# A change to a kernel

A Trainium2 kernel in raw Bass. Each change is traced through the code before it is run; then its result is given, and at the end why.

## The inputs

The reference program's inputs, by name, type and shape:

~~~text
L0_attn_x: float32 [4, 2048, 256]
L0_attn_Wq: float32 [256, 256]
L0_attn_Wk: float32 [256, 256]
L0_attn_Wv: float32 [256, 256]
L0_attn_Wb: float32 [16, 256]
L0_attn_Wo: float32 [256, 256]
L0_attn_conv_q: float32 [256, 4]
L0_attn_conv_k: float32 [256, 4]
L0_attn_conv_v: float32 [256, 4]
L0_attn_o_norm_w: float32 [16]
L0_ffn_gate_w: float32 [32, 256]
L0_ffn_gate_bias: float32 [32]
L0_ffn_expert_gate: float32 [32, 128, 256]
L0_ffn_expert_up: float32 [32, 128, 256]
L0_ffn_expert_down: float32 [32, 256, 128]
L0_ffn_shared_gate: float32 [256, 256]
L0_ffn_shared_up: float32 [256, 256]
L0_ffn_shared_down: float32 [256, 256]
L1_attn_A_log: float32 [16]
L1_attn_B: float32 [16, 256]
L1_attn_C: float32 [256, 16]
L1_attn_D: float32 [256]
L1_attn_W_delta: float32 [256, 256]
L1_attn_b_delta: float32 [256]
L1_ffn_weight: float32 [256, 256]
L1_ffn_bias: float32 [256]
~~~

## The kernel

This version passes the check below. Parts that the changes do not touch are left out, as marked.

~~~python
import concourse.bass as bass
from concourse import mybir
from contextlib import ExitStack
import itertools
B, D, H, HD = 4, 256, 16, 16
P = 128
G = D // P
TB = 128
CH = 32
NC = TB // CH
N = B * TB
KC = 4
# ... lines 13 to 20 left out
ROW = D + 3 * TOPK
# ... lines 22 to 36 left out
        bank = banks[turn % len(banks)]
# ... lines 38 to 42 left out
        bank, use = self.place[name, i]
# ... lines 44 to 46 left out
        bank, use = self.place[name, i]
# ... lines 48 to 54 left out
    def wait(self, engine, back=0):
# ... lines 56 to 64 left out
def stages(j, NB):
    on = {s: j + ahead for s, ahead in (("A", 2), ("B", 1), ("C", 0), ("P", -1)) if 0 <= j + ahead < NB}
    if "P" in on and on["P"] + 1 in (NB * 11 // 16, NB):
        on["H"] = int(on["P"] + 1 == NB)
    return on
def network_kernel(nc, x, wproj, wo, wdelta, wb_state, wgate, wc_state, wshared, wexp, wquant, sel,
# ... lines 71 to 121 left out
    with ExitStack() as ctx:
# ... lines 123 to 129 left out
        identity = sb("identity", [P, P])
# ... lines 131 to 167 left out
        zeros = sb("zeros", [P, 2 * ROW])
# ... lines 169 to 171 left out
        w_proj = sb1("w_proj", [P, G, 4, D])
# ... lines 173 to 184 left out
        a_c = sb1("a_c", [P, CH, 2 * H])
        tu = sb1("tu", [P, 2, CH, CH])
        tmp = sb1("tmp", [P, 2 * 240])
        tt = sb1("tt", [P, 2, CH, 2 * H])
        pt = sb1("pt", [P, 2, NC, H, CH])
# ... lines 190 to 207 left out
        before = sb1("before", [P, P])
# ... lines 209 to 213 left out
        o_rs = sb1("o_rs", [P, NC * H])
        xT1 = sb1("xT1", [P, G, N])
        stats, mv, std, off = ({ph: sb1(f"{name}_{ph}", [P, NC] + tail) for ph in ("pre", "route")}
# ... lines 217 to 268 left out
        for ph in ("tail", "quant"):
            for room, name, tail in ((stats, "stats", [6]), (mv, "mv", [2]), (std, "std", []), (off, "off", [])):
                room[ph] = sb(f"{name}_{ph}", [P, NC] + tail)
        ps = ctx.enter_context(nc.psum_tensor("ps", [P, 8, 512], F32))
        ST, AP, RU, QP = 3, 4, 6, 7
# ... lines 274 to 281 left out
        s_var, s_ln, s_std, s_off, s_xn = ({ph: sem(f"{name}_{ph}") for ph in PHASES}
# ... lines 283 to 288 left out
        s_wqr = sem("s_wqr")
        s_hist = sem("s_hist")
        s_conv = sem("s_conv")
        s_silu = sem("s_silu")
        s_values = sem("s_values")
        s_sq = sem("s_sq")
        s_n2s = sem("s_n2s")
        s_nln = sem("s_nln")
        s_norm = sem("s_norm")
        s_kn = sem("s_kn")
        s_prod = sem("s_prod")
        s_nq = sem("s_nq")
        s_kne = sem("s_kne")
        s_ap = sem("s_ap")
        s_apf = sem("s_apf")
        s_tt = sem("s_tt")
        s_r = sem("s_r")
        s_qs = sem("s_qs")
        s_kt = sem("s_kt")
        s_bv = sem("s_bv")
        s_oT = sem("s_oT")
        s_rev = sem("s_rev")
        s_tr = sem("s_tr")
        s_uev = sem("s_uev")
        s_ku = sem("s_ku")
        s_pu = sem("s_pu")
        s_sev = sem("s_sev")
        s_oev = sem("s_oev")
        s_osq = sem("s_osq")
        s_ored = sem("s_ored")
        s_oln = sem("s_oln")
        s_orn = sem("s_orn")
        s_on = sem("s_on")
        s_took = sem("s_took")
        s_idx = sem("s_idx")
        s_diag = sem("s_diag")
        s_route = sem("s_route")
        s_x1 = sem("s_x1")
        s_scat = [sem(f"s_scat{n}") for n in range(UNDER)]
        s_dA, s_dB, s_dP, s_dT = (sem(f"s_d{n}") for n in "ABPT")
        s_tabf = sem("s_tabf")
        s_tab = sem("s_tab")
        s_ztab = sem("s_ztab")
        s_zero = sem("s_zero")
        s_ends = [sem(f"s_ends{h}") for h in range(HALVES)]
        s_xt = [sem(f"s_xt{n}") for n in range(NX)]
        s_wr = [sem(f"s_wr{n}") for n in range(NW)]
        s_2s = sem("s_2s")
        s_ys = [sem(f"s_ys{n}") for n in range(NY)]
        s_yg = [sem(f"s_yg{n}") for n in range(NG)]
        s_comb = sem("s_comb")
        s_spi = sem("s_spi")
        s_sp = sem("s_sp")
        s_da = sem("s_da")
        s_hs = sem("s_hs")
        s_store = [sem(f"s_store{n}") for n in range(2)]
        s_d3, s_dq, s_dR = sem("s_d3"), sem("s_dq"), sem("s_dR")
        constants = ((identity[:], ident), (a_log[:], alog),
                     (o_norm[:], onorm), (w_proj[:], wproj), (conv_w[:], convw), (ones_head[:], heads),
                     (w_o[:], wo), (w_gate[:], wgate), (gbias_row[:], gbrow), (lower_tri[:], lower),
                     (w_shared[:], wshared),
                     (ones_mean[:], mean), (b_delta[:], bdelta))
        later = ((qa0.rearrange("p (o d) -> p o d", d=D), wquant), (w_delta[:], wdelta), (w_bs[:], wb_state), (d_diag[:].rearrange("p k d -> p (k d)"), drow))
        later += tuple((w_cs[32 * b:32 * b + 32, :], wc_state[32 * b:32 * b + 32, b * D:(b + 1) * D])
                           for b in range(B))
        later += tuple((bias_row[:, m * D:(m + 1) * D], brow[0:1, :]) for m in range(2))
        ALL_CONST = 16 * len(constants)
        ALL_LATER = 16 * len(later)
        CHUNKS = NC * NB
        SENT = NC * TOPK
        def scattered(engine, n):
            for m in range(UNDER):
                engine.wait_ge(s_scat[m], 16 * ((n + UNDER - 1 - m) // UNDER))
        block = ctx.enter_context(nc.Block())
        def quad(b):
            return slice(32 * b, 32 * b + 32)
        def by_quadrant(dram, sbuf):
            for b in range(B):
                yield dram[b].rearrange("(c t) d -> t c d", t=CH), sbuf[quad(b)]
        @block.tensor
# ... lines 369 to 375 stand in the diff
                    pe.wait_ge(s_xe[bank], use)
                return bank
            def done(last, bank):
                last.then_inc(s_xf[bank], 1)
            banks, tile_banks = (0, 1, 2), TILE_BANKS
            def turn_rows(name, i, src, *gs):
                for g in gs or range(G):
                    bank = into(f"{name}{g}", i)
                    for c in range(NC):
                        last = pe.transpose(ps[:, bank, c * P:(c + 1) * P], src[:, c, g * P:(g + 1) * P],
                                            identity[:])
                    done(last, bank)
            def pairs(i, c):
                pe.wait_ge(s_kne, 2 * (i + 1))
                pe.wait_ge(s_nq, i + 1)
                pe.wait_ge(s_apf, NC * i + c)
                for b in range(B):
                    for e in range(2):
                        for g in range(G):
                            at = slice(b * TB + c * CH, b * TB + (c + 1) * CH)
                            for q in range(4):
                                last = pe.matmul(ps[quad(q), AP + g, b * 128 + e * 64:b * 128 + e * 64 + 64],
                                                 kne[quad(q), e, g, at], nq[quad(q), i % 2, :, g, at],
                                                 start=True, stop=True)
                last.then_inc(s_ap, 1)
            def from_state(j, c):
                n = NC * j + c
                pe.wait_ge(s_nq, j + 1)
                pe.wait_ge(s_sev, n + 1)
                if n:
                    pe.wait_ge(s_uev, n)
                    pe.wait_ge(s_oev, n)
                for kind, bank in ((0, RU), (1, QP)):
                    for g in range(G):
                        for b in range(B):
                            for q in range(4):
                                last = pe.matmul(ps[quad(q), bank, 32 * (4 * g + b):32 * (4 * g + b) + 32],
                                                 nq[quad(q), j % 2, kind, g, b * TB + c * CH:b * TB + (c + 1) * CH],
                                                 s_sb[quad(q), g, b, :], start=kind == 0 or (g == 0 and b == 0),
                                                 stop=kind == 0, skip_group_check=kind == 1)
# ... lines 416 to 421 stand in the diff
                pe.wait_ge(s_tt, 2 * j + c // 2 + 1)
                for u in range(H):
                    for q in range(4):
# ... lines 425 to 430 stand in the diff
                pe.wait_ge(s_uev, n + 1)
                pe.wait_ge(s_kt, j + 1)
                for g in range(G):
                    for b in range(B):
                        for q in range(4):
                            last = pe.matmul(ps[quad(q), ST, 32 * (4 * g + b):32 * (4 * g + b) + 32],
                                             kt[quad(q), j % 2, g, b, c, :],
                                             u_sb[quad(q), 32 * (4 * g + b):32 * (4 * g + b) + 32],
                                             start=False, stop=True, skip_group_check=True)
                last.then_inc(s_ku, 1)
            def to_output(j, c):
                n = NC * j + c
                pe.wait_ge(s_uev, n + 1)
                pe.wait_ge(s_apf, n + 1)
                for u in range(H):
                    for q in range(4):
# ... lines 447 to 452 stand in the diff
                turn_rows("XT", i, xn, g)
            def project(i, *ns):
                for n in ns:
                    w, g = n // G, n % G
                    ring.emptied(pe, "XT0", i)
                    ring.emptied(pe, "XT1", i)
                    bank = into(f"PROJ{n}", i)
                    for k in range(G):
                        last = pe.matmul(ps[:, bank, :], w_proj[:, k, w, g * P:(g + 1) * P], xT[:, k, :],
                                         start=k == 0, stop=k == G - 1)
                    done(last, bank)
            def value_taps(i, g):
                n = 2 * G + g
                bank = into(f"TAP{n}", i)
                ring.emptied(pe, f"PROJ{n}", i)
                for k in range(KC):
                    last = pe.matmul(ps[:, bank, :].rearrange("p (b t) -> p b t", b=B), v_taps[:, g, k, :],
                                     raw[:, n, :, k:k + TB], start=k == 0, stop=k == KC - 1)
                done(last, bank)
            def norms(i, *ns):
                for n in ns:
                    bank = into(f"NORM{n}", i)
                    pe.wait_ge(s_sq, 4 * i + n + 1)
                    done(pe.matmul(ps[:, bank, :], ones_head[:], sq[:, n, :], start=True, stop=True), bank)
            def attention(p, *ms):
                pe.wait_ge(s_oT, p + 1)
                for m in ms:
                    bank = into(f"WO{m}", p)
                    for c in (2 * m, 2 * m + 1):
                        for k in range(G):
                            last = pe.matmul(ps[:, bank, (c % 2) * D:(c % 2 + 1) * D], oT[:, k, c * P:(c + 1) * P],
                                             w_o[:, k, :], start=k == 0, stop=k == G - 1)
                    done(last, bank)
            def route_turn(p, g):
                pe.wait_ge(s_xn["route"], p + 1)
                turn_rows("RT", p, xn_r[:, p % NR, :, 0:D], g)
            def logits(p):
                bank = into("LG", p)
                ring.emptied(pe, "RT0", p)
                ring.emptied(pe, "RT1", p)
                for c in range(NC):
                    for k in range(G):
                        last = pe.matmul(ps[:, bank, c * E:(c + 1) * E], xT1[:, k, c * P:(c + 1) * P],
                                         w_gate[:, k, :], start=k == 0, stop=k == G - 1)
                done(last, bank)
            def shared_up(p, name, part, n):
                ring.emptied(pe, "RT0", p)
                ring.emptied(pe, "RT1", p)
                bank = into(f"{name}{n}", p)
                for k in range(G):
                    at = part * G * EI + k * EI
                    last = pe.matmul(ps[:, bank, :], w_shared[:, n, at:at + EI], xT1[:, k, :],
                                     start=k == 0, stop=k == G - 1)
                done(last, bank)
            def shared_down(p):
                ring.emptied(pe, "SU0", p)
                ring.emptied(pe, "SU1", p)
                for m in range(2):
                    bank = into(f"SD{m}", p)
                    for c in (2 * m, 2 * m + 1):
                        for n in range(SHARED):
                            last = pe.matmul(ps[:, bank, (c % 2) * D:(c % 2 + 1) * D], h_s[:, n, c * P:(c + 1) * P],
                                             w_shared[:, n, 2 * G * EI:], start=n == 0, stop=n == SHARED - 1)
                            if c == 2 * m + 1 and n == SHARED - 1:
                                done(last, bank)
                            yield
            def ranks(p):
                pe.wait_ge(s_took, p + 1)
                bank = into("RK", p)
                pe.matmul(ps[:, bank, 0:NC * E], before[:], took[:].rearrange("p c e -> p (c e)"),
                          start=True, stop=False)
                done(pe.matmul(ps[:, bank, 0:NC * E], ones_all[:], macc[:, 0:NC, :].rearrange("p c e -> p (c e)"),
                               start=False, stop=True), bank)
            def tables(h):
                bank = into("CN", h)
                done(pe.matmul(ps[:, bank, 0:E], ones_all[:], macc[:, NC, :], start=True, stop=True), bank)
                if h:
                    slots(2)
                pe.wait_ge(s_tabf, h + 1)
                bank = into("TB", h)
                done(pe.transpose(ps[0:8, bank, 0:P], tab_f[:].rearrange("p w q -> p (w q)"), identity[:]), bank)
                pe.wait_ge(s_diag, h + 1)
                bank = into("BC", h)
                done(pe.matmul(ps[:, bank, 0:NQ * P], ones_all[:], diag[:].rearrange("p q n -> p (q n)"),
                               start=True, stop=True), bank)
            for j in range(-2, NB):
                on = stages(j, NB)
                a, b_, p = on.get("A"), on.get("B"), on.get("P")
# ... lines 541 to 546 stand in the diff
                for _ in down:
                    pass
                if C:
                    solved(j, 0)
                if Bs:
                    pairs(b_, 1)
                if Ps:
                    attention(p, 0)
                    attention(p, 1)
                if Bs:
                    pairs(b_, 2)
                if C:
                    to_state(j, 0)
                if A:
                    input_turn(a, 0)
                    input_turn(a, 1)
                if Bs:
                    pairs(b_, 3)
                if Ps:
                    route_turn(p, 1)
                if A:
                    project(a, 2)
                if C:
                    to_output(j, 0)
                if A:
                    project(a, 3)
                if C:
                    from_state(j, 1)
                if A:
                    project(a, 0)
                    project(a, 5)
                if Ps:
                    route_turn(p, 0)
                if A:
                    project(a, 1)
                if C:
                    solved(j, 1)
                if Ps:
                    shared_up(p, "SG", 0, 0)
                if C:
                    to_state(j, 1)
                if Ps:
                    shared_up(p, "SU", 1, 0)
                if C:
                    to_output(j, 1)
                if A:
                    value_taps(a, 1)
                    project(a, 7)
                    project(a, 4)
                if Ps:
                    shared_up(p, "SG", 0, 1)
                if C:
                    from_state(j, 2)
                if Ps:
                    logits(p)
                    shared_up(p, "SU", 1, 1)
                if C:
                    solved(j, 2)
                if A:
                    project(a, 6)
                if C:
                    to_state(j, 2)
                    to_output(j, 2)
                if A:
                    value_taps(a, 0)
                    norms(a, 0)
                if C:
                    from_state(j, 3)
                if A:
                    norms(a, 1)
                    norms(a, 3)
                    norms(a, 2)
                if C:
                    solved(j, 3)
# ... lines 621 to 626 stand in the diff
                    tables(on["H"])
            def turn_tile(t):
                pe.wait_ge(s_xt[t % NX], 16 * (t // NX + 1))
                bank = into("T", t)
                for k in range(G):
                    for r in range(parts(t)):
                        last = pe.transpose(ps[:, bank, k * TILE + r * P:k * TILE + (r + 1) * P],
                                            xt[:, t % NX, r, k * P:(k + 1) * P], identity[:])
                done(last, bank)
            def up_tile(t):
                w = weights_of[t]
                pe.wait_ge(s_wr[w % NW], 16 * (w // NW + 1))
                ring.emptied(pe, "T", t)
                bank = into("GU", t)
                wide = parts(t) * P
                for half in range(2):
                    for k in range(G):
                        at = half * G * EI + k * EI
                        last = pe.matmul(ps[:, bank, half * TILE:half * TILE + wide], wr[:, w % NW, at:at + EI],
                                         xT2[:, t % NH, k, 0:wide], start=k == 0, stop=k == G - 1)
                done(last, bank)
            def down_tile(t):
                ring.emptied(pe, "GU", t)
                bank = into("YT", t)
                for r in range(parts(t)):
                    last = pe.matmul(ps[:, bank, r * D:(r + 1) * D], h2[:, t % NH, r * P:(r + 1) * P],
                                     wr[:, weights_of[t] % NW, 2 * G * EI:], start=True, stop=True)
                done(last, bank)
            def slots(n):
                for _ in range(n):
                    t = next(tiles, None)
                    if t is None:
                        return
                    if t < NT:
                        up_tile(t)
                    if t >= LAG:
                        down_tile(t - LAG)
                    if t + LEAD < NT:
                        turn_tile(t + LEAD)
            p = NB - 1
            pe.wait_ge(s_sev, CHUNKS + 1)
            pe.wait_ge(s_apf, CHUNKS)
            pe.wait_ge(s_uev, CHUNKS)
            pe.wait_ge(s_oev, CHUNKS)
            tiles = iter(range(NT + LAG))
            for _ in shared_down(p - 1):
                pass
            for t in range(LEAD):
                turn_tile(t)
            slots(2)
            attention(p, 0)
            attention(p, 1)
            slots(3)
            route_turn(p, 1)
            route_turn(p, 0)
            slots(1)
            shared_up(p, "SG", 0, 0)
            shared_up(p, "SU", 1, 0)
            shared_up(p, "SG", 0, 1)
            logits(p)
            shared_up(p, "SU", 1, 1)
            slots(4)
            ranks(p)
            for _ in shared_down(p):
                pass
            slots(4)
            tables(1)
            tile_banks = ALONE_BANKS
            slots(NTH[0] - EARLY)
            tile_banks = TILE_BANKS
            def delta_turns(i):
                pe.wait_ge(s_xn["tail"], i + 1)
                turn_rows("XT3", i, xa)
            def deltas(i):
                ring.emptied(pe, "XT30", i)
                ring.emptied(pe, "XT31", i)
                for g in range(G):
                    bank = into(f"DP{g}", i)
                    for k in range(G):
                        last = pe.matmul(ps[:, bank, :], w_delta[:, k, g * P:(g + 1) * P], xT3[:, k, :],
# ... lines 707 to 729 left out
            def quant_rows(i, *ms):
                for m in ms:
                    bank = into(f"QO{m}", i)
                    pe.matmul(ps[:, bank, :], ones_all[0:1, :], bias_row[0:1, :], start=True, stop=False,
                              skip_group_check=True)
# ... lines 735 to 739 left out
                    for c in (2 * m, 2 * m + 1):
                        for k in range(G):
                            last = pe.matmul(ps[:, bank, (c % 2) * D:(c % 2 + 1) * D],
                                             quantT[:, k, c * P:(c + 1) * P], w_quant[:, k, :],
                                             start=False, stop=True, skip_group_check=True)
                    done(last, bank)
            def skips(i):
                for m in range(2):
                    bank = into(f"Y{m}", i)
                    for c in (2 * m, 2 * m + 1):
                        for k in range(G):
                            at = (c % 2) * D + k * P
                            pe.matmul(ps[:, bank, at:at + P], xT3[:, k, c * P:(c + 1) * P], d_diag[:, k, :],
                                      start=c % 2 == 0 and k == 0, stop=False, skip_group_check=True)
            def outputs(i):
                pe.wait_ge(s_hs, i + 1)
                for m in range(2):
                    bank = ring.place[f"Y{m}", i][0]
                    for c in (2 * m, 2 * m + 1):
                        for b in range(B):
                            last = pe.matmul(ps[quad(b), bank, (c % 2) * D:(c % 2 + 1) * D],
                                             hs[quad(b), c * CH:(c + 1) * CH], w_cs[quad(b), :],
                                             start=False, stop=True, skip_group_check=True)
                    done(last, bank)
            pe.wait_ge(s_wqr, 1)
            for g in range(G):
                bank = into(f"WQ{g}", 0)
                for n in range(G):
                    last = pe.transpose(ps[:, bank, n * P:(n + 1) * P],
                                        qa0[:, n * D + g * P:n * D + (g + 1) * P], identity[:])
# ... lines 770 to 809 left out
        def _(sp):
# ... lines 811 to 831 left out
            for h in range(HALVES):
                sp.dma_start(xs[h][E * CAP:E * CAP + TILE, :].rearrange("(p r) d -> p (r d)", r=2), zeros[:])\
                    .then_inc(s_zero, 16)
            def clear_end(h, e):
                sp.wait_ge(s_ztab, h + 1)
                at = sp.value_load(ztab[0:1, h, e:e + 1], min_val=0, max_val=ROWS - TILE)
                sp.dma_start(xs[h][bass.ds(at, P), :], zeros[:, 0:ROW]).then_inc(s_ends[h], 16)
# ... lines 839 to 876 left out
            def slots(n):
                for _ in range(n):
# ... lines 879 to 940 left out
        def _(pool):
# ... lines 942 to 973 left out
            for j in range(2, NB):
                for w, (products, begun, room) in enumerate(wide_products(j)):
# ... lines 976 to 978 left out
                    for _ in range(room):
# ... lines 980 to 998 left out
        def _(act):
# ... lines 1000 to 1038 left out
            def new_rows(j, c):
# ... lines 1040 to 1043 left out
                nc.scalar.activation(o[:, j % 2, :, c].rearrange("p g b m -> p g (b m)"),
                                     ps[:, QP, 0:D].rearrange("p (g n) -> p g n", g=G), ACT.Copy).then_inc(s_oev, 1)
            def new_values(j, c):
# ... lines 1047 to 1051 left out
                nc.scalar.activation(u_sb[:], ps[:, RU, D:2 * D], ACT.Copy).then_inc(s_uev, 1)
# ... lines 1053 to 1227 left out
            def slots(n):
                for _ in range(n):
# ... lines 1230 to 1333 left out
        def _(dve):
# ... lines 1335 to 1399 left out
            V.memset(zeros[:], 0.0).then_inc(s_init, 1)
# ... lines 1401 to 1418 left out
            sI.did(V.tensor_reduce(eye[:], identity[:].rearrange("p (q t) -> p t q", t=CH), AX.X, ALU.add))
            sI.did(V.tensor_reduce(s_mask[:], ones_head[:].rearrange("p (q t) -> p t q", t=2 * HD), AX.X, ALU.add))
            sI.did(V.tensor_tensor_scan(upto[:], ones_all[:], identity[:], zero_col[:], ALU.mult, ALU.add))
            sI.did(V.memset(caps[:], float(CAP)))
            for g in range(G):
                for k in range(KC):
                    sI.did(V.tensor_scalar(v_taps[:, g, k, :], identity[:], conv_w[:, 2, g, k:k + 1], None, ALU.mult))
# ... lines 1426 to 1428 left out
            sI.did(V.tensor_tensor(before[:], upto[:], identity[:], ALU.subtract))
# ... lines 1430 to 1508 left out
            def pair_tiles(i, c):
# ... lines 1510 to 1515 left out
                sB.did(V.tensor_tensor(a_c[:, :, (c % 2) * H:(c % 2 + 1) * H],
                                       got[:, :, 0, :].rearrange("p u t -> p t u"),
                                       m_strict[:].unsqueeze(2).broadcast_to([P, CH, H]), ALU.mult))
                V.tensor_tensor(pt[:, i % 2, c], got[:, :, 1, :], m_incl[:].unsqueeze(1).broadcast_to([P, H, CH]),
# ... lines 1520 to 1544 left out
            def right_side(j, c):
# ... lines 1546 to 1548 left out
                V.tensor_tensor(r_sb[:].rearrange("p (n m) -> p n m", m=2 * HD),
                                ps[:, RU, 0:D].rearrange("p (n m) -> p n m", m=2 * HD),
                                bv[:, j % 2, :, :, c, :].rearrange("p g b m -> p (g b) m"), ALU.add).then_inc(s_rev, 1)
            def new_state(j, c):
# ... lines 1553 to 1555 left out
                V.tensor_tensor(s_sb[:].rearrange("p g b m -> p (g b) m"),
                                ps[:, ST, 0:D].rearrange("p (n m) -> p n m", m=2 * HD),
# ... lines 1558 to 1562 left out
            def head_norm(p):
# ... lines 1564 to 1566 left out
                V.tensor_tensor(rows, rows, o_rs[:].unsqueeze(2).broadcast_to([P, NC * H, HD]), ALU.mult)\
# ... lines 1568 to 1681 left out
            def tables(h):
# ... lines 1683 to 1752 left out
                V.tensor_tensor(diag[:], identity[:].unsqueeze(1).broadcast_to([P, NQ, P]),
# ... lines 1754 to 1781 left out
            for j in range(-2, NB):
# ... lines 1783 to 1864 left out
                if "H" in on:
                    tables(on["H"])
# ... lines 1867 to 1894 left out
            def slots(n):
                for _ in range(n):
# ... lines 1897 to 1927 left out
            for p in range(NB):
                if p == NB - 1:
                    dve.wait_ge(s_later, ALL_LATER)
                    V.tensor_tensor(d_diag[:], d_diag[:], identity[:].unsqueeze(1).broadcast_to([P, G, P]), ALU.mult)\
# ... lines 1932 to 2028 left out
def kernel(**inputs):
# ... lines 2030 to 2040 left out
    ct = np.zeros((B, 32, B, D), np.float32)
# ... lines 2042 to 2084 left out
~~~

## The check

Each version is built for the chip and then run in the instruction-level simulator with its race detector on. The run must end, and the outputs must be finite and agree with the reference within bounds. A version can fail by a data race, a semaphore race, a deadlock, NaN or inf, wrong values, a read of memory that it has not written, or a refusal by the build. The simulator fills memory that was never written with NaN and refuses most reads of bytes that still belong to an earlier tile.

## Change 1, to the kernel above

~~~diff
--- before.py
+++ after.py
@@ -369,7 +369,7 @@
         def _(pe):
             pe.wait_ge(s_const, ALL_CONST)
             pe.wait_ge(s_ready, 1)
-            pe.matmul(ps[:, ST, 0:D], identity[:], zeros[:, 0:D], start=True, stop=True)
+            pe.matmul(ps[:, ST, :], identity[:], zeros[:, 0:2 * D], start=True, stop=True)
             def into(name, i):
                 bank, use = ring.take(name, i, tile_banks.get(name, banks))
                 if use:
@@ -416,6 +416,10 @@
                     if kind == 0:
                         last.then_inc(s_r, 1)
                 last.then_inc(s_qs, 1)
+            def keep_busy(n):
+                for _ in range(n):
+                    pe.matmul(ps[:, ST, D:2 * D], identity[:], w_proj[:, 0, 0, :], start=False, stop=True,
+                              skip_group_check=True)
             def solved(j, c):
                 n = NC * j + c
                 pe.wait_ge(s_rev, n + 1)
@@ -425,6 +429,8 @@
                         last = pe.matmul(ps[quad(q), RU, D + u * HD:D + (u + 1) * HD],
                                          tt[quad(q), c // 2, :, (c % 2) * H + u],
                                          r_sb[quad(q), u * HD:(u + 1) * HD], start=True, stop=True)
+                    if u == H // 2:
+                        keep_busy(1)
                 last.then_inc(s_tr, 1)
             def to_state(j, c):
                 n = NC * j + c
@@ -447,6 +453,8 @@
                         last = pe.matmul(ps[quad(q), QP, u * HD:(u + 1) * HD], pt[quad(q), j % 2, c, u, :],
                                          u_sb[quad(q), u * HD:(u + 1) * HD], start=False, stop=True,
                                          skip_group_check=True)
+                    if u == H // 2:
+                        keep_busy(1)
                 last.then_inc(s_pu, 1)
             def input_turn(i, g):
                 pe.wait_ge(s_xn["pre"], i + 1)
@@ -541,6 +549,7 @@
                 A, Bs, C, Ps = a is not None, b_ is not None, "C" in on, p is not None
                 down = shared_down(j - 2) if j >= 2 else iter(())
                 if C:
+                    keep_busy(3)
                     from_state(j, 0)
                 if Bs:
                     pairs(b_, 0)
@@ -621,6 +630,7 @@
                 if Ps:
                     ranks(p)
                 if C:
+                    keep_busy(2)
                     to_output(j, 3)
                     to_state(j, 3)
                 if "H" in on:
~~~

### Trace

1. The hunks.
- Hunk 1: the opening matmul widens from `ps[:, ST, 0:D]` to `ps[:, ST, :]`, and its read from `zeros[:, 0:D]` to `zeros[:, 0:2 * D]`. ST = 3, D = 256.
- Hunk 2: new `keep_busy(n)`, matmuls of `identity` by `w_proj[:, 0, 0, :]` into `ps[:, ST, D:2 * D]` with `start=False`, no wait and no increment.
- Hunk 3: one call in `solved` at u = 8 (bank RU = 6, `s_tr`).
- Hunk 4: one call in `to_output` at u = 8 (bank QP = 7, `s_pu`).
- Hunk 5: `keep_busy(3)` before `from_state(j, 0)`.
- Hunk 6: `keep_busy(2)` before `to_output(j, 3)`.

2. Hunk 1, shapes. The output is 512 fp32 columns, exactly one bank. `zeros` has `2 * ROW` columns with `ROW = D + 3 * TOPK`, so at least 512, and the slice is in bounds. `V.memset(zeros[:], 0.0)` writes the whole tensor, so columns 256:512 come from the same instruction as columns 0:256. The link from `s_init` to `s_ready` is left out. Columns 0:256 of bank 3 start at zero as before.

3. Hunk 2, operands. `w_proj[:, 0, 0, :]` is [128, 256] in SBUF and `identity` is [128, 128], giving [128, 256], which matches columns 256:512. Both are in `constants`, covered by `pe.wait_ge(s_const, ALL_CONST)`. Do the dtypes match? `identity` comes from `sb` and `w_proj` from `sb1`, whose definitions are left out. `before`, from `sb1`, is computed from `identity`, and `w_proj` is filled by a DMA in the same list; nothing printed shows a mismatch. The target columns are first written by hunk 1.

4. Written bits. `start=False` clears nothing, so the state in columns 0:256, which `to_state` accumulates with `start=False`, keeps its bits. Columns 256:512 grow by `w_proj` per call: 3 + 2 + 4 + 4 = 13 calls per block, a finite sum. The printed reader `new_state` takes `ps[:, ST, 0:D]` only. If bank 3 is reused after the loop, the printed groups there open with `start=True`. Values are unaffected.

5. Hunks 3 and 4, the signal. `last` is assigned only in the q loop, so `last.then_inc(s_tr, 1)` and `s_pu` still sit on the matmul u = 15, q = 3. Counts are unchanged, and no wait is added that could close a cycle.

6. Bank 3 against VectorE. The Trainium skill, "PSUM — Partial Sum Buffer", states that a TensorE write and a VectorE read in one bank and quadrant collide even on disjoint columns. `keep_busy` writes all 128 partitions, so every quadrant. `new_state` for chunk n reads bank 3 after `to_state` raises `s_ku`. The wait `pe.wait_ge(s_sev, n + 1)` in `from_state`, which reads `s_sb`, and the final `CHUNKS + 1` fit one initial increment plus one per `new_state`. The incrementing line is left out. On that count chunk n's read ends at `s_sev` = n + 2.

7. Is each call ordered after that read?
- In `solved(j, c)`, n = 4j + c: `from_state(j, c)` came earlier with `s_sev >= n + 1`, so chunk n − 1's read is done. Chunk n's read needs `to_state(j, c)`, issued later. Clear.
- `keep_busy(2)` and the call in `to_output(j, 3)`: both precede `to_state(j, 3)` and follow `from_state(j, 3)`. Clear by the same argument.
- `to_output(0, 0)`: the printed order is `to_state(j, 0)`, then `input_turn`, `pairs`, `project`, then `to_output(j, 0)`. Its waits are `s_uev >= 1` and `s_apf >= 1`. The wait `s_sev >= 2` comes only in `from_state(0, 1)`, afterwards. The waits between concern `s_xn`, `s_kne`, `s_nq`, `s_apf` and the ring. Whether one of them falls after `new_state(0, 0)` on VectorE depends on lines 1783 to 1864, left out.
- `to_output(j, 2)` directly follows `to_state(j, 2)`. For j = 0, n = 2: `s_ku` reaches 3, releasing `new_state(0, 2)`. The waits `s_uev >= 3` (already met in `to_state`) and `s_apf >= 3` (from `pair_tiles` of an earlier trip) do not name it. After 36 small matmuls, `keep_busy(1)` writes bank 3 with nothing ordering it against the read. The same holds for n = 4j + 2 on middle and last trips.
- `keep_busy(3)` at j = 1 follows `to_state(0, 3)` immediately unless `tables` intervenes, and precedes the wait `s_sev >= 5`. It is unordered against `new_state(0, 3)`, and so for every j ≥ 1.

8. Bank 3 on TensorE.

9. Weighing. Shapes, initialisation, values and semaphore counts close. The unordered pair, a TensorE write of bank 3 and VectorE's read in `new_state`, exists on every schedule, at the latest in `to_output(0, 2)`. The bytes are disjoint, so the failure rests on the conflict being counted per bank, as the skill page describes. A dtype refusal is possible but unshown. The forecast is a PSUM bank conflict reported as a data race.

Verdict before the run: it fails with a data race (chance of passing: 14 in 100).

### Result

The version failed with a data race.

~~~text
PsumBankConflict: PSUM bank conflict (core 0): PE WRITE(ps) and the earlier DVE READ(ps) both use PSUM bank 3, partitions 0-31, and nothing orders them: the earlier instruction is DVE instruction #206 and engine PE is only synchronized with DVE instructions through #205.
Prior Instruction I-50688 : DVE TensorTensor wait:S[s_qs]>=1 out=[dt.float32@s_sb_set:[[256, 128], [1, 256]]] in=[dt.float32@ps_set+1536:[[4096, 128], [1, 256]], dt.float32@s_mask_set:[[32, 128], [0, 8], [1, 32]]] op=AluOpType.mult  update:S[s_sev]++1
Current Instruction I-965 :  PE Matmult out=[dt.float32@ps_set+1792:[[4096, 128], [1, 256]]] in=[dt.float32@w_proj_set:[[2048, 128], [1, 256]], dt.float32@identity_set:[[128, 128], [1, 128]]] start_tensor_calc=False stop_tensor_calc=True tile_size=(128, 128) tile_position=(0, 0) 
~~~

## Trying a fix

Step 7 found it: I-965 is `keep_busy` in `to_output(0, 0)`; DVE #206, raising `s_sev`, is `new_state(0, 0)`. Bank QP is PE's from `from_state` to `s_pu`, so every call fits there once `keep_busy(3)` follows `from_state(j, 0)`. `w_proj`, read past its last `project`, is likely reused; `zeros` is safer.

~~~diff
--- before.py
+++ after.py
@@ -419,5 +419,5 @@
             def keep_busy(n):
                 for _ in range(n):
-                    pe.matmul(ps[:, ST, D:2 * D], identity[:], w_proj[:, 0, 0, :], start=False, stop=True,
+                    pe.matmul(ps[:, QP, D:2 * D], identity[:], zeros[:, 0:D], start=False, stop=True,
                               skip_group_check=True)
             def solved(j, c):
@@ -550,6 +550,6 @@
                 down = shared_down(j - 2) if j >= 2 else iter(())
                 if C:
+                    from_state(j, 0)
                     keep_busy(3)
-                    from_state(j, 0)
                 if Bs:
                     pairs(b_, 0)
~~~

Every filler now follows `from_state` of its chunk, whose `s_oev` wait ends the previous read of bank QP, and precedes that chunk's `s_pu`, which the next read likely awaits. No wait or count is added. Columns `D:2 * D` of QP have no printed user, and `start=False` spares the open sums. A left-out reader of bank 7 with another order is the remaining risk, and a small one. Chance of passing: 87 in 100.

The patched version passed the check.

The run confirms that the fillers in bank QP meet no unordered access. The patch cures the fault and adds no wait, but `keep_busy(3)` no longer runs ahead of `from_state(j, 0)`. "`w_proj` ... is likely reused" guessed at left-out lines: no run showed it, nor tested the swap to `zeros` alone. That the read of bank QP awaits `s_pu` also rests on left-out lines, with the passing run as its support. The widened opening matmul has lost its printed use and could go back. The patched version was not run on a chip.

## Why change 1 failed

The rule comes from the Trainium skill, "PSUM — Partial Sum Buffer": two engines must be ordered per bank and quadrant, even on disjoint columns. Before the change the loop's printed writer of bank 3 was `to_state`, which follows `pe.wait_ge(s_sev, n + 1)` in `from_state`. A chip would meet the fault when the two accesses overlap in time: the page reports `PSUM_COLLISION` and mostly wrong data for the reader (not run).

The trace in hindsight. The trace's forecast was right. Step 7 decided it, on step 6's bank rule.

Step 7 left `to_output(0, 0)` open on left-out lines and argued from `to_output(0, 2)`. The message shows the read waiting for `s_qs` >= 1, which points to chunk 0 and so to the earlier call, and step 9's "at the latest" held. Step 7 also passes over `to_output(j, 1)`: on the first trip it directly follows `to_state(0, 1)` and is open in the same way as `to_output(0, 2)`.

Step 6 inferred the `s_sev` increment; the message shows it on the bank 3 read. Step 3's dtype doubt rested on left-out lines and is settled: both operands are float32. Step 2 assumed the unprinted link from `s_init` to `s_ready`. Step 8 closed on completion order and tiling mode, and the message does not address it. Step 4's 13 counts matmuls, not calls; `keep_busy` itself is called 10 times per block. Step 7's "every j ≥ 1" goes further than the printed lines show: on the trip after `tables`, its waits on `s_tabf` and `s_diag` may already order the read.

The pass of the patched version fits steps 6 and 7: the fillers changed bank and one moved behind a wait, while no semaphore count changed.

To carry over. When a filler matmul is aimed at unused columns of a PSUM bank, list the ScalarE and VectorE accesses to any column of that bank in the quadrants it writes and find, at every call site, what orders the latest one before the filler and the next one after it. Begin with the first chunk, between the increment that releases the reader and the next wait on its completion.
